# A change to a kernel

A Trainium2 kernel in raw Bass. Each change is traced through the code before it is run; then its result is given, and at the end why.

## The inputs

From the reference program:

~~~python
kernel_name = 'mk_vit_tower_cls_d2_tok_img768_r4_572872'
~~~

The reference program's inputs, by name, type and shape:

~~~text
x: float32 [32, 3, 112, 112]
cls_tok: float32 [1, 1, 192]
L0_tok_W: float32 [192, 768]
L0_attn_V_w: float32 [16, 192]
L0_attn_U_w: float32 [192, 16]
L0_attn_E1_w: float32 [64, 192]
L0_attn_E1_b: float32 [64]
L0_attn_E2_w: float32 [3, 64]
L0_attn_E2_b: float32 [3]
L0_attn_a_base: float32 [192]
L0_attn_a_delta: float32 [192]
L0_attn_C_w: float32 [192, 192]
L0_attn_G_w: float32 [192, 192]
L0_attn_G_b: float32 [192]
L0_ffn_Wg: float32 [192, 8]
L0_ffn_W1: float32 [8, 192, 768]
L0_ffn_b1: float32 [8, 768]
L0_ffn_W2: float32 [8, 768, 192]
L0_ffn_b2: float32 [8, 192]
L1_attn_Wqr: float32 [192, 192]
L1_attn_Wqi: float32 [192, 192]
L1_attn_Wkr: float32 [192, 192]
L1_attn_Wki: float32 [192, 192]
L1_attn_Wv: float32 [192, 192]
L1_ffn_enc_w: float32 [192, 64]
L1_ffn_enc_b: float32 [64]
L1_ffn_sw_w: float32 [64, 8]
L1_ffn_sw_b: float32 [8]
L1_ffn_w1: float32 [8, 192, 64]
L1_ffn_b1: float32 [8, 64]
L1_ffn_w2: float32 [8, 64, 192]
L1_ffn_b2: float32 [8, 192]
~~~

## The kernel

This version passes the check below. Parts that the changes do not touch are left out, as marked.

~~~python
from contextlib import ExitStack
import concourse.bass as bass
from concourse import mybir
ALU = mybir.AluOpType
ACT = mybir.ActivationFunctionType
AX = mybir.AxisListType
F32 = mybir.dt.float32
I32 = mybir.dt.int32
P = 128
B, T, D = 32, 50, 192
FG = 96
HALF = 64
CB = 8
CT = CB * T
CW = CB * HALF
TILES = CB // 2
CHUNKS = B // CB
NT = B // 2
KC = 6
E = 8
# ... lines 21 to 24 left out
HEADS, DH = 12, 16
HG = 3
EPS = 1e-5
HW = 2 * T
# ... lines 29 to 31 left out
MOE_TILES = 2 * B * T // P + E - 1
TABLE = MOE_TILES + 4
# ... lines 34 to 39 stand in the diff
OFF = 1e18
def build(nc, A, out):
    with ExitStack() as ctx:
        here = [SBUF_START]
        def sb(name, shape, dt=F32):
            size = 4
            for n in shape[1:]:
                size *= n
            t = nc.alloc_sbuf_tensor_at(name, shape, dt, offset=here[0])
            here[0] += -(-size // 32) * 32
            return t
        def sem(name):
            return ctx.enter_context(nc.semaphore(name))
# ... lines 53 to 56 left out
        ps = ctx.enter_context(nc.psum_tensor("ps", [P, 8, 512], F32))
# ... lines 58 to 77 left out
        def two(name, shape, dt=F32):
            return [sb(f"{name}{u}", shape, dt) for u in range(2)]
        stats = two("stats", [P, TILES, 6])
        meanvar = two("meanvar", [P, TILES, 2])
        rstd = two("rstd", [P, TILES])
        x_tok = two("x_tok", [P, TILES, D])
        xT = two("xT", [FG + E, 2, CW])
        h = sb("h", [P, NT, D])
        ramp = sb("ramp", [P, TABLE])
# ... lines 87 to 91 left out
        row_index = sb("row_index", [P, 1])
        in_first = sb("in_first", [P, 1])
        in_second = sb("in_second", [P, 1])
        valid = sb("valid", [P, 1])
        skip = sb("skip", [P, 1])
        region = sb("region", [P, E])
# ... lines 98 to 102 left out
        best = two("best", [P, TILES])
        second_exp = two("second_exp", [P, TILES])
        rank = two("rank", [P, TILES, E])
        others = two("others", [P, TILES, E])
        chosen = two("chosen", [P, TILES + 1, E])
        row_of = two("row_of", [P, TILES, E])
        row_sum = two("row_sum", [P, 2, TILES])
# ... lines 110 to 120 stand in the diff
        n_tiles = sb("n_tiles", [P, E])
        ones_e = sb("ones_e", [P, E])
        tiles_to = sb("tiles_to", [P, E])
        tile_expert = sb("tile_expert", [P, TABLE])
        tiles_behind = sb("tiles_behind", [P, TABLE])
        live = sb("live", [P, TABLE])
        tile_row = sb("tile_row", [P, TABLE])
        load_row = sb("load_row", [P, TABLE])
# ... lines 129 to 135 stand in the diff
        zT = two("zT", [RE + 16, CW])
        gelu_e = two("gelu_e", [64, CT])
        lam = two("lam", [FG, 2, CW])
        sT = two("sT", [FG, 2, CW])
# ... lines 140 to 146 stand in the diff
        b1 = sb("b1", [P, E, HC])
        w2 = sb("w2", [P, E, HC * D])
# ... lines 149 to 151 left out
        behind = sb("behind", [P, TABLE, E - 1])
        here[0] = shared
        wq = sb("wq", [FG, 2, HG * P])
# ... lines 155 to 163 left out
        tiles_at = here[0]
        s_hidT = two("s_hidT", [P, 4, CW])
# ... lines 166 to 172 stand in the diff
        b1_act_now = two("b1_act_now", [P, HC // 2])
        b1_dve_now = two("b1_dve_now", [P, HC // 2])
        hidT = two("hidT", [P, HC, P])
        ys = two("ys", [P, D])
        here[0] = max(here[0], layer_two_at)
        q = two("q", [P, HG, CW])
        vals = two("vals", [P, CB, HEADS // 2, 2, VW])
# ... lines 180 to 183 left out
        y_first = two("y_first", [P, TILES, D])
        y_second = two("y_second", [P, TILES, D])
        squares = two("squares", [P, HEADS, 2, T])
        sc_max = two("sc_max", [P, TILES * HEADS])
        probsT = two("probsT", [P, HEADS // 2, P])
        inv_sum = two("inv_sum", [P, HEADS])
# ... lines 190 to 193 left out
        s_sum = two("s_sum", [P, TILES])
        s_prob = two("s_prob", [P, TILES])
# ... lines 196 to 203 stand in the diff
        embedded = sem("embedded")
        ident_zero = sem("ident_zero")
# ... lines 206 to 217 left out
        route_step = sem("route_step")
        second_done = sem("second_done")
        chosen_done = sem("chosen_done")
# ... lines 221 to 227 stand in the diff
        null_zero = sem("null_zero")
        tails_zero = sem("tails_zero")
# ... lines 230 to 239 left out
        xs_in = sem("xs_in")
# ... lines 241 to 243 left out
        w1_act_done = sem("w1_act_done")
        w1_dve_done = sem("w1_dve_done")
        hidT_act_done = sem("hidT_act_done")
# ... lines 247 to 253 stand in the diff
        moe_added = sem("moe_added")
# ... lines 255 to 317 left out
        h_done = sem("h_done")
# ... lines 319 to 325 stand in the diff
            return bass.AP(ap.tensor, ap.offset, [list(ap.ap[0]), [0, n], *map(list, ap.ap[1:])])
        def count(cc, u):
            return 2 * cc + u + 1
        def chunk_of(buf, cc, u):
            return buf[:, bass.ds((2 * cc + u) * TILES, TILES), :]
        def tile_of(buf, cc, u, i):
            return buf[:, bass.ds((2 * cc + u) * TILES + i, 1), :].rearrange("p i d -> p (i d)")
        def spread(ap, n):
            return bass.AP(ap.tensor, ap.offset, [*map(list, ap.ap), [0, n]])
# ... lines 335 to 355 left out
        def zero_tails(engine, experts):
            engine.wait_ge(next_rows_done, 1)
            for e in experts:
                row = engine.value_load(next_row_int[0:1, e:e + 1], min_val=0, max_val=NULL_ROW - P)
                engine.dma_start(xs_dram[bass.ds(row, P), :], zeros[:, :]).then_inc(
                    tails_zero if experts[0] == 0 else act_tails_zero, 16)
        with nc.Block() as block:
            @block.sync
            def _(sp):
                def load_patches(c):
                    sp.dma_start(patches[c % 2][:, :, :], A["patches"][c]).then_inc(patches_in[c % 2], 16)
                def load_expert(e):
                    sp.dma_start(w1_low[:, e, :], A["W1_low"][e]).then_inc(w_in, 16)
                    sp.dma_start(w1_high[:, e, :], A["W1_high"][e]).then_inc(w_in, 16)
# ... lines 370 to 377 stand in the diff
                                 A["patches"][0][:, :, 2 * P * half:2 * P * half + 2 * P]
                                 ).then_inc(patches_in[0] if half else first_patches_in, 16)
                sp.wait_ge(cls_zero, 1)
                for row in (0, HALF):
                    sp.dma_start(cls[row:row + 1, :], A["cls"]).then_inc(cls_in, 16)
                load_patches(1)
                for dst, src in loads:
                    sp.dma_start(dst, src).then_inc(load, 16)
# ... lines 386 to 388 left out
                for c in range(2, CHUNKS):
                    sp.wait_ge(patch_done, c - 1)
                    load_patches(c)
                for e in range(E // 2, E):
# ... lines 393 to 398 stand in the diff
                sp.wait_ge(off_done, 1)
                for e in range(E):
                    sp.dma_start(s_w1[FG + e:FG + e + 1, 1, R1 * e:R1 * e + R1], A["s_b1"][e:e + 1, :]).then_inc(late_in, 16)
# ... lines 402 to 408 stand in the diff
                    sp.wait_ge(scattered[u], MOVES * PAIRS)
                for v in range(2):
# ... lines 411 to 430 stand in the diff
                        sp.dma_start(
                            out[CT * c:CT * c + CT, :].rearrange("(i two t) d -> two t i d", two=2, t=T)[half],
                            out_tok[c % 2][HALF * half:HALF * half + T, :, :]).then_inc(out_done, 16)
                sp.wait_ge(out_done, 32 * CHUNKS)
            @block.gpsimd
            def _(pool):
# ... lines 437 to 442 left out
                nc.gpsimd.iota(ramp_int[:, :], [[1, TABLE]], base=0, channel_multiplier=0).then_inc(ramp_done, 1)
# ... lines 444 to 465 left out
                def scatter(u, tiles):
                    for i in tiles:
                        for k in range(2):
                            nc.gpsimd.indirect_dma_start(
                                out=xs_dram[:, :], out_offset=bass.IndirectOffsetOnAxis(ap=rows[u][:, k, i:i + 1], axis=0),
                                in_=x2_tok[u][:, i, :], in_offset=None, bounds_check=ROWS - 1,
                                oob_is_err=False).then_inc(scattered[u], 16)
                for u in range(2):
                    inverse_deviation(0, u, count(0, u))
                for pair in range(PAIRS):
# ... lines 476 to 479 left out
                    pool.wait_ge(rows_done, count(pair, 0))
                    scatter(0, range(TILES - 1))
                    if pair < PAIRS - 1:
                        inverse_deviation(0, 1, count(pair + 1, 1))
                    scatter(0, range(TILES - 1, TILES))
                    pool.wait_ge(rows_done, count(pair, 1))
                    scatter(1, range(TILES))
                for u in range(2):
                    pool.wait_ge(scattered[u], MOVES * PAIRS)
                pool.wait_ge(table_done, 1)
                for u in range(2):
# ... lines 491 to 520 stand in the diff
            def _(pe):
                def turn(norm, u, banks, n):
                    pe.wait_ge(x_done[norm], n)
                    for g in range(2):
                        for i in range(TILES):
                            mm = pe.transpose(ps[0:FG, banks + g, P * i:P * i + P],
                                              (x2_tok if norm == 1 else x_tok)[u][:, i, FG * g:FG * g + FG],
                                              ident[:, :])
                        mm.then_inc(xT_in_psum[norm], 1)
                def group_there(norm, n, g):
                    pe.wait_ge(xT_done[norm], 2 * n - 1 + g)
                pe.wait_ge(first_load, 16)
                X = [0, 4]
                Y = [2, 6]
                def embed(pair, u, tiles=range(TILES)):
                    if pair or u:
                        pe.wait_ge(patches_in[u], 16 * pair + 16)
                    else:
                        pe.wait_ge(first_patches_in, 16)
                    if pair:
                        pe.wait_ge(tanh_g_done, count(pair - 1, u))
# ... lines 542 to 679 left out
                for cc in range(PAIRS):
# ... lines 681 to 716 left out
                    def scores(t):
                        u, i = divmod(t, TILES)
                        if t < 2:
                            pe.wait_ge(kk_act_done, 2 * count(cc, t))
# ... lines 721 to 728 stand in the diff
                                                   kk[u][32 * r:32 * r + 32, j, 2 * i + b, :, :],
                                                   start=True, stop=True)
                        mm.then_inc(scores_in_psum, 1)
                    normed(0)
                    queries_keys(0, range(HG))
# ... lines 734 to 741 left out
                    for t in range(2 * TILES + 1):
                        if t < 2 * TILES:
# ... lines 744 to 751 left out
                            for pr in range(HEADS // 2):
                                h0 = HEADS * i + 2 * pr
                                mm = pe.transpose(ps[:, W[t % 2] + pr // 3, P * (pr % 3):P * (pr % 3) + P],
                                                  sc[u][:, h0:h0 + 2, :].rearrange("p h k -> p (h k)"), ident[:, :])
                            mm.then_inc(pT_in_psum, 1)
                        if t >= 1:
                            u, i = divmod(t - 1, TILES)
                            slot = (t - 1) % 2
                            pe.wait_ge(pT_act_done, 8 * cc + t)
# ... lines 761 to 768 stand in the diff
                            mm.then_inc(ctx_in_psum, 1)
# ... lines 770 to 814 left out
            def _(act):
# ... lines 816 to 823 left out
                X = [0, 4]
                Y = [2, 6]
                for cc in range(PAIRS):
# ... lines 827 to 832 left out
                    for u in range(2):
                        act.wait_ge(bu_done, 2 * cc + u + 1)
                        for g in range(2):
                            last = nc.scalar.activation(seqs(lam[u][:, g, :]), packed(ps[0:FG, X[u] + g, 0:CT]),
# ... lines 837 to 839 left out
                        for g in range(2):
                            last = nc.scalar.activation(seqs(lam[u][:, g, :]), seqs(lam[u][:, g, :]),
# ... lines 842 to 871 left out
                with act.Fori(0, MOE_TILES // 2) as tt:
                    for v in range(2):
# ... lines 874 to 876 left out
                        for m in range(3):
                            last = nc.scalar.activation(hidT[v][:, m, :], ps[:, 4 + 2 * v, P * m:P * m + P],
# ... lines 879 to 886 left out
                for cc in range(PAIRS):
# ... lines 888 to 891 left out
                    def low_values(u):
                        act.wait_ge(v_in_psum, count(cc, u))
                        for bank in range(2):
                            last = nc.scalar.copy(
# ... lines 896 to 960 left out
            def _(dve):
                X = [0, 4]
                Y = [2, 6]
                nc.vector.memset(cls[:, :], 0.0).then_inc(cls_zero, 1)
                for u in range(2):
                    nc.vector.memset(lam[u][:, :, :], 0.0)
                    nc.vector.memset(zT[u][RE:RE + 16, :], 0.0)
# ... lines 968 to 974 stand in the diff
                nc.vector.tensor_copy(ramp[:, :], ramp_int[:, :]).then_inc(ramp_copied, 1)
                dve.wait_ge(ramp_copied, 1)
                nc.vector.tensor_scalar(in_first[:, :], row_index[:, :], float(T), None, ALU.is_lt)
                nc.vector.tensor_scalar(in_second[:, :], row_index[:, :], float(HALF), None, ALU.is_ge).then_inc(ramp_copied, 1)
                dve.wait_ge(ramp_copied, 2)
                nc.vector.scalar_tensor_tensor(in_second[:, :], row_index[:, :], float(HALF + T), in_second[:, :],
                                               ALU.is_lt, ALU.mult).then_inc(ramp_copied, 1)
                dve.wait_ge(ramp_copied, 3)
# ... lines 983 to 988 stand in the diff
                nc.vector.tensor_scalar(next_row[:, :], ramp[:, 0:E], float(SLOTS), None, ALU.mult)
                for u in range(2):
                    last = nc.vector.memset(chosen[u][:, TILES, :], 0.0)
                last.then_inc(const_done, 1)
# ... lines 993 to 999 stand in the diff
                nc.vector.tensor_scalar(half_e2_b[:, :], e2_b[:, :], 0.5, None, ALU.mult).then_inc(lam_coef_done, 1)
                dve.wait_ge(tanh_done, 1)
                nc.vector.tensor_scalar(lam_scale[:, :], tanh_delta[:, :], 0.25, None, ALU.mult).then_inc(lam_coef_done, 1)
                nc.vector.scalar_tensor_tensor(lam_mid[:, :], tanh_delta[:, :], 0.5, a_base[:, :], ALU.mult,
                                               ALU.add).then_inc(lam_mid_done, 1)
                dve.wait_ge(lam_mid_done, 1)
                nc.vector.tensor_scalar(lam_bias[:, :], lam_mid[:, :], 0.5, None, ALU.mult).then_inc(lam_coef_done, 1)
                def norm_stats(norm, u, src, n):
                    for i in range(TILES):
                        last = nc.vector.bn_stats(stats[u][:, i, :], src(i))
                    last.then_inc(stats_done[norm], 1)
                    dve.wait_ge(stats_done[norm], n)
                    for i in range(TILES):
                        last = nc.vector.bn_aggr(meanvar[u][:, i, :], stats[u][:, i, :])
                    last.then_inc(var_done[norm], 1)
# ... lines 1015 to 1021 stand in the diff
                    n = count(pair, u)
                    def src(i):
                        return h_plus_x[u][:, i, :]
                    dve.wait_ge(patch_done, n)
                    nc.vector.tensor_tensor(tok(h_plus_x[u]), tokv(X[u]), spread_tiles(cls[:, :]),
                                            ALU.add).then_inc(embedded, 1)
# ... lines 1028 to 1031 left out
                    nc.vector.tensor_tensor(h_plus_x[u][:, :, :], h_plus_x[u][:, :, :], x_tok[u][:, :, :],
                                            ALU.add).then_inc(hx_done, 1)
# ... lines 1034 to 1036 left out
                for cc in range(PAIRS):
                    if cc == PAIRS - 1:
                        nc.vector.memset(s_w1[FG:FG + E, 1, :], -OFF).then_inc(off_done, 1)
                    for u in range(2):
                        n = 2 * cc + u + 1
                        dve.wait_ge(tanh_lam_done, n)
                        for g in range(2):
                            last = nc.vector.tensor_scalar(seqs(lam[u][:, g, :]), seqs(lam[u][:, g, :]), 0.5, 0.5,
                                                           ALU.mult, ALU.add)
                        last.then_inc(lam_done, 1)
                        dve.wait_ge(lam_done, n)
                        dve.wait_ge(bu_done, n)
                        for g in range(2):
                            last = nc.vector.tensor_tensor_scan(sT[u][:, g, :], lam[u][:, g, :], ps[0:FG, Y[u] + g, :],
                                                                0.0, ALU.mult, ALU.add)
                        last.then_inc(scan_done, 1)
                    for u in range(2):
# ... lines 1054 to 1056 left out
                        nc.vector.scalar_tensor_tensor(gelu_y[u][:, :, :], tanh_g[u][:, :, :], 1.0, gelu_y[u][:, :, :],
                                                       ALU.add, ALU.mult).then_inc(gated_done, 1)
                        dve.wait_ge(gated_done, n)
                        dve.wait_ge(hx_done, n)
                        nc.vector.scalar_tensor_tensor(h[:, bass.ds((2 * cc + u) * TILES, TILES), :],
                                                       gelu_y[u][:, :, :], 0.5, h_plus_x[u][:, :, :],
                                                       ALU.mult, ALU.add).then_inc(h_done, 1)
                        dve.wait_ge(h_done, n)
# ... lines 1065 to 1070 stand in the diff
                        k = ROW_STEPS * (2 * cc + u)
                        got = ps[:, Y[u], 64:64 + TILES * E].rearrange("p (i e) -> p i e", e=E)
                        dve.wait_ge(ranks_in_psum, n)
                        nc.vector.tensor_tensor(row_of[u][:, :, :], got, repeat(next_row[:, :], TILES),
                                                ALU.add).then_inc(row_step, 1)
                        dve.wait_ge(row_step, k + 1)
                        nc.vector.tensor_tensor(next_row[:, :], ps[:, Y[u], 64 + TILES * E:64 + (TILES + 1) * E],
                                                next_row[:, :], ALU.add).then_inc(row_step, 1)
                        nc.vector.tensor_tensor(rank[u][:, :, :], chunk_of(all_first, cc, u), row_of[u][:, :, :],
                                                ALU.mult).then_inc(row_step, 1)
                        nc.vector.tensor_tensor(others[u][:, :, :], chunk_of(all_second, cc, u), row_of[u][:, :, :],
                                                ALU.mult).then_inc(row_step, 1)
                        dve.wait_ge(row_step, k + 4)
                        nc.vector.tensor_reduce(row_sum[u][:, 0, :], rank[u][:, :, :], AX.X, ALU.add)
# ... lines 1085 to 1093 stand in the diff
                        k = ROUTE_STEPS * (2 * cc + u)
                        if u == 1 and cc == PAIRS - 1:
                            rows_of(0)
                        dve.wait_ge(logits_in_psum, n)
                        nc.vector.tensor_reduce(r_max[u][:, :], got, AX.X, ALU.max).then_inc(route_step, 1)
                        dve.wait_ge(route_step, k + 1)
                        nc.vector.tensor_tensor(r_shift[u][:, :, :], got, spread(r_max[u][:, :], E),
                                                ALU.subtract).then_inc(r_shifted, 1)
                        first, second = chunk_of(all_first, cc, u), chunk_of(all_second, cc, u)
                        gates = chunk_of(all_gates, cc, u)
                        dve.wait_ge(r_shifted, n)
                        nc.vector.scalar_tensor_tensor(rank[u][:, :, :], r_shift[u][:, :, :], TIE,
# ... lines 1106 to 1114 stand in the diff
                        nc.vector.scalar_tensor_tensor(others[u][:, :, :], first, -2.0, r_exp[u][:, :, :],
                                                       ALU.mult, ALU.add).then_inc(route_step, 1)
                        nc.vector.tensor_reduce(r_sum[u][:, :], r_exp[u][:, :, :], AX.X, ALU.add).then_inc(route_step, 1)
                        dve.wait_ge(route_step, k + 5)
                        nc.vector.tensor_reduce(second_exp[u][:, :], others[u][:, :, :], AX.X, ALU.max).then_inc(route_step, 1)
                        dve.wait_ge(route_step, k + 6)
                        nc.vector.reciprocal(gates[:, :, 0], r_sum[u][:, :]).then_inc(route_step, 1)
                        dve.wait_ge(route_step, k + 7)
                        nc.vector.tensor_tensor(rank[u][:, :, :], others[u][:, :, :], spread(second_exp[u][:, :], E),
                                                ALU.is_equal).then_inc(route_step, 1)
                        dve.wait_ge(route_step, k + 8)
                        nc.vector.tensor_tensor(gates[:, :, 1], second_exp[u][:, :], gates[:, :, 0], ALU.mult)
                        dve.wait_ge(route_step, k + 9)
                        nc.vector.tensor_tensor(rank[u][:, :, :], rank[u][:, :, :], repeat(expert_rank[:, :], TILES),
                                                ALU.mult).then_inc(route_step, 1)
                        dve.wait_ge(route_step, k + 10)
                        nc.vector.tensor_reduce(best[u][:, :], rank[u][:, :, :], AX.X, ALU.max).then_inc(route_step, 1)
                        dve.wait_ge(route_step, k + 11)
# ... lines 1133 to 1144 left out
                def linked(ins):
                    steps[0] += 1
                    ins.then_inc(table_step, 1)
                    dve.wait_ge(table_step, steps[0])
# ... lines 1149 to 1165 left out
                linked(nc.vector.scalar_tensor_tensor(load_row[:, :], tile_row[:, :], -float(NULL_ROW), live[:, :],
                                                      ALU.add, ALU.mult))
                nc.vector.tensor_scalar(load_row_int[:, :], load_row[:, :], float(NULL_ROW), None, ALU.add)
                nc.vector.tensor_copy(tile_expert_int[:, :], tile_expert[:, :]).then_inc(table_done, 1)
                dve.wait_ge(table_done, 1)
                dve.wait_ge(w_in, WEIGHTS)
                for v in range(2):
                    e = dve.value_load(tile_expert_int[0:1, v:v + 1], min_val=0, max_val=E - 1)
# ... lines 1174 to 1186 stand in the diff
                    nc.vector.tensor_copy(high_now[v][:, :], w1_high[:, bass.ds(e, 1), :].rearrange("p e n -> p (e n)")
                                          ).then_inc(w1_dve_done, 1)
                with dve.Fori(0, MOE_TILES // 2) as tt:
                    for v in range(2):
                        dve.wait_ge(ys_in_psum, YSP0 + 2 * tt + v - 1)
                        dve.wait_ge(hid_in_psum, 2 * tt + v + 1)
                        dve.wait_ge(w1_dve_done, 2 * tt + v + 1)
                        for m in range(3):
                            last = nc.vector.tensor_scalar(hidT[v][:, 3 + m, :], ps[:, 5 + 2 * v, P * m:P * m + P],
                                                           b1_dve_now[v][:, m:m + 1], 0.0, ALU.add, ALU.max)
# ... lines 1197 to 1205 stand in the diff
                                                ALU.add).then_inc(ys_done, 1)
                dve.wait_ge(ys_in_psum, YSP0 + MOE_TILES)
                dve.wait_ge(vals_zero, 1)
                for u in range(2):
                    nc.vector.memset(vals[u][0:HALF, :, :, 0, DH:VW], 1.0)
                    nc.vector.memset(vals[u][HALF:P, :, :, 1, DH:VW], 1.0)
                    nc.vector.memset(xeT[u][0:R1, :], 0.0)
                    nc.vector.memset(xeT[u][R1:R1 + 1, :], 1.0)
                    nc.vector.memset(sc[u][:, :, T:HALF], 0.0)
# ... lines 1215 to 1228 stand in the diff
                                tile_of(h, pair, u, i), ALU.mult, ALU.add)
                        last.then_inc(added, 1)
                        dve.wait_ge(added, count(pair, u))
                    norm_stats(2, u, lambda i: tile_of(h, pair, u, i), count(pair, u))
                def start(pair):
                    add_experts(pair, 0)
                    norm_apply(2, 0, lambda i: tile_of(h, pair, 0, i), count(pair, 0))
# ... lines 1236 to 1238 left out
                for cc in range(PAIRS):
# ... lines 1240 to 1244 left out
                    def high_values(u):
                        dve.wait_ge(v_in_psum, count(cc, u))
                        for bank in range(2):
                            last = nc.vector.tensor_copy(
# ... lines 1249 to 1340 left out
                    for u in range(2):
# ... lines 1342 to 1346 left out
                        for i in range(TILES):
                            last = nc.vector.scalar_tensor_tensor(
# ... lines 1349 to 1415 left out
~~~

## The check

Each version is built for the chip and then run in the instruction-level simulator with its race detector on. The run must end, and the outputs must be finite and agree with the reference within bounds. A version can fail by a data race, a semaphore race, a deadlock, NaN or inf, wrong values, a read of memory that it has not written, or a refusal by the build. The simulator fills memory that was never written with NaN and refuses most reads of bytes that still belong to an earlier tile.

## Change 1, to the kernel above

~~~diff
--- before.py
+++ after.py
@@ -34,6 +34,8 @@
 MOST_TILES = SLOTS // P - 1
 NULL_ROW = E * SLOTS
 ROWS = NULL_ROW + P
+ROW = D + 2
+Y_ROWS = NT * P
 SKIP = float(1 << 20)
 SBUF_START = 16512
 TIE = -2.0 ** -25
@@ -110,11 +112,11 @@
         rows = two("rows", [P, 2, TILES], I32)
         all_first = sb("all_first", [P, NT, E])
         all_second = sb("all_second", [P, NT, E])
-        all_rows = sb("all_rows", [P, 2, NT])
-        row_move = sb("row_move", [P, 2, NT])
-        moved = sb("moved", [P, E])
-        y_sum = sb("y_sum", [P, 2, NT])
-        y_rows = sb("y_rows", [P, 2, NT], I32)
+        place = sb("place", [P, NT])
+        second_part = sb("second_part", [P, 1])
+        y_place = two("y_place", [P, 1])
+        y_place_now = two("y_place_now", [P, 1], I32)
+        is_second = two("is_second", [P, 1])
         all_gates = sb("all_gates", [P, NT, 2])
         counts = sb("counts", [P, E])
         steps128 = sb("steps128", [P, MOST_TILES])
@@ -129,7 +131,7 @@
         tile_expert_int = sb("tile_expert_int", [P, TABLE], I32)
         load_row_int = sb("load_row_int", [P, TABLE], I32)
         next_row_int = sb("next_row_int", [P, E], I32)
-        zeros = sb("zeros", [P, D])
+        zeros = sb("zeros", [P, ROW])
         shared = here[0]
         patches = two("patches", [P, KC, CW])
         h_plus_x = two("h_plus_x", [P, TILES, D])
@@ -140,7 +142,7 @@
         gelu_at = here[0]
         gelu_y = two("gelu_y", [P, TILES, D])
         tanh_g = two("tanh_g", [P, TILES, D])
-        x2_tok = two("x2_tok", [P, TILES, D])
+        x2_tok = two("x2_tok", [P, TILES, ROW])
         experts_at = here[0]
         w1_low = sb("w1_low", [P, E, HID])
         w1_high = sb("w1_high", [P, E, HID // 2])
@@ -166,7 +168,7 @@
         out_tok = two("out_tok", [P, TILES, D])
         layer_two_at = here[0]
         here[0] = tiles_at
-        xs = two("xs", [P, D + HALF])
+        xs = two("xs", [P, D + HALF + 2])
         xsT = two("xsT", [P, 2, P])
         low_now = two("low_now", [P, HID])
         high_now = two("high_now", [P, HID // 2])
@@ -196,8 +198,8 @@
         s_rank = two("s_rank", [P, TILES, E])
         s_best = two("s_best", [P, TILES])
         s_onehot = two("s_onehot", [P, TILES, E])
-        xs_dram = nc.dram_tensor("xs_dram", (ROWS, D), F32, kind="Internal").ap()
-        ys_dram = nc.dram_tensor("ys_dram", (MOE_TILES * P, D), F32, kind="Internal").ap()
+        xs_dram = nc.dram_tensor("xs_dram", (ROWS, ROW), F32, kind="Internal").ap()
+        ys_dram = nc.dram_tensor("ys_dram", (2 * Y_ROWS, D), F32, kind="Internal").ap()
         first_load = sem("first_load")
         load = sem("load")
         cls_in = sem("cls_in")
@@ -221,7 +223,10 @@
         ranks_in_psum = sem("ranks_in_psum")
         rows_done = sem("rows_done")
         off_done = sem("off_done")
-        y_rows_done = sem("y_rows_done")
+        place_done = sem("place_done")
+        is_second_done = sem("is_second_done")
+        y_place_done = sem("y_place_done")
+        y_place_now_done = sem("y_place_now_done")
         ramp_copied = sem("ramp_copied")
         row_step = sem("row_step")
         scattered = [sem("scattered0"), sem("scattered1")]
@@ -247,7 +252,8 @@
         hidT_dve_done = sem("hidT_dve_done")
         ys_in_psum = sem("ys_in_psum")
         ys_done = sem("ys_done")
-        ys_stored = sem("ys_stored")
+        ys_stored = [sem("ys_stored0"), sem("ys_stored1")]
+        ys_free = sem("ys_free")
         vals_zero = sem("vals_zero")
         gathered = [[sem(f"gathered_{name}{u}") for u in range(2)] for name in ("first", "second")]
         first_added = sem("first_added")
@@ -319,7 +325,7 @@
         tanh_done = sem("tanh_done")
         out_done = sem("out_done")
         PAIRS = CHUNKS // 2
-        STORED0, YS0, YSP0 = 16, 2, 2
+        FREE0, YS0, YSP0 = 2, 2, 2
         MOVES = 2 * TILES * 16
         ROUTE_STEPS, ROW_STEPS = 11, 5
         def repeat(ap, n):
@@ -370,8 +376,8 @@
                     sp.dma_start(w2[:, e, :], A["W2"][e]).then_inc(w_in, 16)
                     sp.dma_start(b2[:, e, :], A["b2"][e].to_broadcast([P, D])).then_inc(w_in, 16)
                 def load_rows(v, row):
-                    sp.dma_start(xs[v][:, 0:D], xs_dram[bass.ds(row, P), :]).then_inc(xs_in, 16)
-                    sp.dma_start(xs[v][:, D:D + HALF], xs_dram[bass.ds(row, P), P:D]).then_inc(xs_in, 16)
+                    sp.dma_start(xs[v][:, 0:D], xs_dram[bass.ds(row, P), 0:D]).then_inc(xs_in, 16)
+                    sp.dma_start(xs[v][:, D:D + HALF + 2], xs_dram[bass.ds(row, P), P:ROW]).then_inc(xs_in, 16)
                 sp.dma_start(w_tok[:, :, :], A["w_tok"]).then_inc(first_load, 16)
                 for half in range(2):
                     sp.dma_start(patches[0][:, :, 2 * P * half:2 * P * half + 2 * P],
@@ -393,6 +399,8 @@
                     load_expert(e)
                 sp.wait_ge(const_done, 1)
                 sp.dma_start(xs_dram[NULL_ROW:NULL_ROW + P, :], zeros[:, :]).then_inc(null_zero, 16)
+                sp.dma_start(ys_dram[:, :].rearrange("(s t) d -> s t d", t=HALF)[:, T:HALF, :],
+                             repeat(zeros[0:2 * Y_ROWS // HALF, 0:D], HALF - T)).then_inc(null_zero, 16)
                 sp.wait_ge(patch_done, CHUNKS)
                 for dst, src in late_loads:
                     sp.dma_start(dst, src).then_inc(late_in, 16)
@@ -402,7 +410,7 @@
                 zero_tails(sp, range(E // 2))
                 sp.wait_ge(table_done, 1)
                 loads_of = [sp.value_load(load_row_int[0:1, v:v + 1], min_val=0, max_val=ROWS - P) for v in range(2)]
-                sp.wait_ge(null_zero, 16)
+                sp.wait_ge(null_zero, 32)
                 sp.wait_ge(tails_zero, 16 * (E // 2))
                 sp.wait_ge(act_tails_zero, 16 * (E // 2))
                 for u in range(2):
@@ -411,20 +419,31 @@
                     load_rows(v, loads_of[v])
                 for v in range(2):
                     sp.wait_ge(xsT_in_psum, v + 1)
+                    sp.wait_ge(y_place_done, v + 1)
                     row = sp.value_load(load_row_int[0:1, v + 2:v + 3], min_val=0, max_val=ROWS - P)
                     load_rows(v, row)
                 with sp.Fori(0, MOE_TILES // 2) as tt:
                     for v in range(2):
                         sp.wait_ge(xsT_in_psum, 2 * tt + v + 3)
+                        sp.wait_ge(y_place_done, 2 * tt + v + 3)
                         row = sp.value_load(load_row_int[0:1, bass.ds(2 * tt + 4 + v, 1)], min_val=0, max_val=ROWS - P)
                         load_rows(v, row)
-                    for v in range(2):
-                        sp.wait_ge(ys_done, YS0 + 2 * tt + v + 1)
-                        sp.dma_start(ys_dram[bass.ds((2 * tt + v) * P, P), :], ys[v][:, :]).then_inc(ys_stored, 16)
-                sp.wait_ge(ys_stored, STORED0 + 16 * MOE_TILES)
+                for v in range(2):
+                    sp.wait_ge(ys_stored[v], 8 * MOE_TILES)
                 sp.wait_ge(w1_act_done, MOE_TILES + 2)
                 sp.wait_ge(w1_dve_done, MOE_TILES + 2)
                 sp.wait_ge(xs_in, 32 * TABLE)
+                def load_ys(c):
+                    for k in range(2):
+                        first = k * Y_ROWS + c * TILES * P
+                        sp.dma_start((y_first, y_second)[k][c % 2][:, :, :],
+                                     ys_dram[first:first + TILES * P, :].rearrange("(i p) d -> p i d", p=P)
+                                     ).then_inc(gathered[k][c % 2], 16)
+                for c in range(2):
+                    load_ys(c)
+                for c in range(2, CHUNKS):
+                    sp.wait_ge(moe_added, c - 1)
+                    load_ys(c)
                 for c in range(CHUNKS):
                     sp.wait_ge(out_ready, c + 1)
                     for half in range(2):
@@ -491,30 +510,20 @@
                     nc.gpsimd.memset(q[u][:, :, :], 0.0)
                     last = nc.gpsimd.memset(vals[u][:, :, :, :, :], 0.0)
                 last.then_inc(vals_zero, 1)
-                def fetch(pair, u, k):
-                    for i in range(TILES):
-                        t = (2 * pair + u) * TILES + i
+                for tt in range(MOE_TILES // 2):
+                    for v in range(2):
+                        pool.wait_ge(y_place_now_done, 2 * tt + v + 1)
+                        pool.wait_ge(ys_done, YS0 + 2 * tt + v + 1)
                         nc.gpsimd.indirect_dma_start(
-                            out=(y_first, y_second)[k][u][:, i, :], out_offset=None, in_=ys_dram[:, :],
-                            in_offset=bass.IndirectOffsetOnAxis(ap=y_rows[:, k, t:t + 1], axis=0),
-                            bounds_check=MOE_TILES * P - 1, oob_is_err=False).then_inc(gathered[k][u], 16)
-                pool.wait_ge(y_rows_done, 1)
-                pool.wait_ge(ys_stored, STORED0 + 16 * MOE_TILES)
-                pool.wait_ge(w1_act_done, MOE_TILES + 2)
-                pool.wait_ge(w1_dve_done, MOE_TILES + 2)
-                fetch(0, 0, 0)
-                fetch(0, 0, 1)
-                fetch(0, 1, 0)
+                            out=ys_dram[:, :], out_offset=bass.IndirectOffsetOnAxis(ap=y_place_now[v][:, 0:1], axis=0),
+                            in_=ys[v][:, :], in_offset=None, bounds_check=2 * Y_ROWS - 1,
+                            oob_is_err=False).then_inc(ys_stored[v], 16)
+                    for v in range(2):
+                        pool.wait_ge(ys_stored[v], 16 * tt + 16)
+                        pool.sem_inc(ys_free, 1)
                 for pair in range(PAIRS):
                     inverse_deviation(2, 0, count(pair, 0))
-                    if pair == 0:
-                        fetch(0, 1, 1)
                     inverse_deviation(2, 1, count(pair, 1))
-                    if pair < PAIRS - 1:
-                        for u in range(2):
-                            pool.wait_ge(moe_added, count(pair, u))
-                            fetch(pair + 1, u, 0)
-                            fetch(pair + 1, u, 1)
                     for u in range(2):
                         inverse_deviation(3, u, count(pair, u))
             @block.tensor
@@ -721,8 +730,8 @@
                             pe.wait_ge(kk_dve_done, count(cc, t))
                         else:
                             pe.wait_ge(squares_done, 8 * cc + t - 1)
-                        for b in range(2):
-                            for j in range(HG):
+                        for j in range(HG):
+                            for b in range(2):
                                 for r in range(4):
                                     mm = pe.matmul(ps[HALF * b:HALF * b + HALF, W[t % 2] + r, HW * j:HW * j + HW],
                                                    q[u][32 * r:32 * r + 32, j, P * i + HALF * b:P * i + HALF * b + HALF],
@@ -761,8 +770,8 @@
                             pe.wait_ge(pT_dve_done, 8 * cc + t)
                             if t >= 3:
                                 pe.wait_ge(ctx_scaled, 8 * cc + t - 2)
-                            for b in range(2):
-                                for pr in range(HEADS // 2):
+                            for pr in range(HEADS // 2):
+                                for b in range(2):
                                     mm = pe.matmul(ps[HALF * b:HALF * b + HALF, W[slot] + 2, 2 * VW * pr:2 * VW * pr + 2 * VW],
                                                    probsT[slot][:, pr, HALF * b:HALF * b + HALF],
                                                    vals[u][:, 2 * i + b, pr, :, :], start=True, stop=True)
@@ -968,7 +977,9 @@
                     nc.vector.memset(xT[u][0:FG, :, :], 0.0)
                     last = nc.vector.memset(xT[u][FG:FG + 1, :, :], 1.0)
                 last.then_inc(pads_done, 1)
-                nc.vector.memset(zeros[:, :], 0.0)
+                nc.vector.memset(zeros[:, 0:D], 0.0)
+                nc.vector.memset(zeros[:, D:ROW], SKIP)
+                nc.vector.memset(second_part[:, :], float(Y_ROWS))
                 nc.vector.memset(ones_e[:, :], 1.0)
                 dve.wait_ge(ramp_done, 2)
                 nc.vector.tensor_copy(row_index[:, :], row_index_int[:, :])
@@ -983,6 +994,9 @@
                 nc.vector.tensor_tensor(valid[:, :], in_first[:, :], in_second[:, :], ALU.add).then_inc(ramp_copied, 1)
                 dve.wait_ge(ramp_copied, 4)
                 nc.vector.tensor_scalar(skip[:, :], valid[:, :], -SKIP, SKIP, ALU.mult, ALU.add)
+                nc.vector.tensor_scalar(place[:, :], ramp[:, 0:NT], float(P), None, ALU.mult).then_inc(ramp_copied, 1)
+                dve.wait_ge(ramp_copied, 5)
+                nc.vector.tensor_scalar(place[:, :], place[:, :], row_index[:, 0:1], None, ALU.add).then_inc(place_done, 1)
                 nc.vector.tensor_scalar(expert_rank[:, :], ramp[:, 0:E], -1.0, float(E), ALU.mult, ALU.add)
                 nc.vector.tensor_scalar(steps128[:, :], ramp[:, 0:MOST_TILES], float(P), None, ALU.mult)
                 nc.vector.tensor_scalar(region[:, :], ramp[:, 0:E], float(SLOTS), None, ALU.mult)
@@ -993,7 +1007,7 @@
                 dve.wait_ge(later_done, 1)
                 nc.vector.tensor_scalar(every[:, :], every[:, :], valid[:, 0:1], None, ALU.mult)
                 nc.vector.tensor_scalar(later[:, :], later[:, :], valid[:, 0:1], None, ALU.mult).then_inc(rank_maps_done, 1)
-                for started, at in ((ys_stored, STORED0), (ys_done, YS0),
+                for started, at in ((ys_free, FREE0), (ys_done, YS0),
                                     (ys_in_psum, YSP0)):
                     dve.sem_inc(started, at)
                 dve.wait_ge(load, LOADED)
@@ -1015,7 +1029,7 @@
                 def norm_apply(norm, u, src, n):
                     dve.wait_ge(rstd_done[norm], n)
                     for i in range(TILES):
-                        last = nc.vector.tensor_scalar((x2_tok if norm == 1 else x_tok)[u][:, i, :], src(i), meanvar[u][:, i, 0:1],
+                        last = nc.vector.tensor_scalar((x2_tok if norm == 1 else x_tok)[u][:, i, 0:D], src(i), meanvar[u][:, i, 0:1],
                                                        rstd[u][:, i:i + 1], ALU.subtract, ALU.mult)
                     last.then_inc(x_done[norm], 1)
                 def embedded_norm(pair, u):
@@ -1065,6 +1079,8 @@
                         norm_stats(1, u, lambda i: tile_of(h, cc, u, i), n)
                         if cc:
                             dve.wait_ge(scattered[u], MOVES * cc)
+                        dve.wait_ge(place_done, 1)
+                        nc.vector.tensor_copy(x2_tok[u][:, :, D], place[:, bass.ds((2 * cc + u) * TILES, TILES)])
                         norm_apply(1, u, lambda i: tile_of(h, cc, u, i), n)
                     def rows_of(u):
                         n = count(cc, u)
@@ -1085,9 +1101,7 @@
                         nc.vector.tensor_reduce(row_sum[u][:, 1, :], others[u][:, :, :], AX.X, ALU.add).then_inc(row_step, 1)
                         dve.wait_ge(row_step, k + 5)
                         nc.vector.tensor_scalar(rows[u][:, :, :], row_sum[u][:, :, :], valid[:, 0:1], skip[:, 0:1],
-                                                ALU.mult, ALU.add)
-                        nc.vector.tensor_scalar(all_rows[:, :, bass.ds((2 * cc + u) * TILES, TILES)], row_sum[u][:, :, :],
-                                                valid[:, 0:1], skip[:, 0:1], ALU.mult, ALU.add).then_inc(rows_done, 1)
+                                                ALU.mult, ALU.add).then_inc(rows_done, 1)
                     for u in range(2):
                         n = count(cc, u)
                         got = ps[:, Y[u], 0:TILES * E].rearrange("p (i e) -> p i e", e=E)
@@ -1106,9 +1120,9 @@
                                                        repeat(expert_rank[:, :], TILES),
                                                        ALU.is_ge, ALU.mult).then_inc(route_step, 1)
                         dve.wait_ge(route_step, k + 2)
-                        nc.vector.tensor_reduce(best[u][:, :], rank[u][:, :, :], AX.X, ALU.max).then_inc(route_step, 1)
+                        nc.vector.tensor_reduce(x2_tok[u][:, :, D + 1], rank[u][:, :, :], AX.X, ALU.max).then_inc(route_step, 1)
                         dve.wait_ge(route_step, k + 3)
-                        nc.vector.tensor_tensor(first, rank[u][:, :, :], spread(best[u][:, :], E),
+                        nc.vector.tensor_tensor(first, rank[u][:, :, :], spread(x2_tok[u][:, :, D + 1], E),
                                                 ALU.is_equal).then_inc(route_step, 1)
                         dve.wait_ge(route_step, k + 4)
                         dve.wait_ge(r_exp_done, n)
@@ -1174,13 +1188,16 @@
                     nc.vector.tensor_copy(b1_dve_now[v][:, :], b1[:, bass.ds(e, 1), 3:6].rearrange("p e m -> p (e m)"))
                     nc.vector.tensor_copy(high_now[v][:, :], w1_high[:, bass.ds(e, 1), :].rearrange("p e n -> p (e n)")
                                           ).then_inc(w1_dve_done, 1)
-                linked(nc.vector.tensor_tensor(moved[:, :], tiles_to[:, :], n_tiles[:, :], ALU.subtract))
-                linked(nc.vector.scalar_tensor_tensor(moved[:, :], moved[:, :], float(P), region[:, :], ALU.mult, ALU.subtract))
-                for k, onehot in enumerate((all_first, all_second)):
-                    linked(nc.vector.tensor_tensor(onehot[:, :, :], onehot[:, :, :], repeat(moved[:, :], NT), ALU.mult))
-                    linked(nc.vector.tensor_reduce(row_move[:, k, :], onehot[:, :, :], AX.X, ALU.add))
-                linked(nc.vector.tensor_tensor(y_sum[:, :, :], all_rows[:, :, :], row_move[:, :, :], ALU.add))
-                nc.vector.tensor_scalar(y_rows[:, :, :], y_sum[:, :, :], valid[:, 0:1], None, ALU.mult).then_inc(y_rows_done, 1)
+                def next_place(v, tile, n):
+                    nc.vector.tensor_scalar(is_second[v][:, :], xs[v][:, D + HALF + 1:D + HALF + 2], tile_expert[:, tile],
+                                            float(E), ALU.add, ALU.not_equal).then_inc(is_second_done, 1)
+                    dve.wait_ge(is_second_done, n)
+                    nc.vector.scalar_tensor_tensor(y_place[v][:, :], is_second[v][:, :], second_part[:, 0:1],
+                                                   xs[v][:, D + HALF:D + HALF + 1], ALU.mult,
+                                                   ALU.add).then_inc(y_place_done, 1)
+                dve.wait_ge(xs_in, 64)
+                for v in range(2):
+                    next_place(v, slice(v, v + 1), v + 1)
                 def next_w1(v, tile):
                     e = dve.value_load(tile_expert_int[0:1, tile], min_val=0, max_val=E - 1)
                     nc.vector.tensor_copy(b1_dve_now[v][:, :], b1[:, bass.ds(e, 1), 3:6].rearrange("p e m -> p (e m)"))
@@ -1197,9 +1214,15 @@
                         last.then_inc(hidT_dve_done, 1)
                         dve.wait_ge(hidT_dve_done, 2 * tt + v + 1)
                         next_w1(v, bass.ds(2 * tt + 2 + v, 1))
+                    dve.wait_ge(ys_free, FREE0 + 2 * tt)
+                    dve.wait_ge(xs_in, 64 * tt + 128)
+                    for v in range(2):
+                        dve.wait_ge(y_place_done, 2 * tt + v + 1)
+                        nc.vector.tensor_copy(y_place_now[v][:, :], y_place[v][:, :]).then_inc(y_place_now_done, 1)
+                        dve.wait_ge(y_place_now_done, 2 * tt + v + 1)
+                        next_place(v, bass.ds(2 * tt + 2 + v, 1), 2 * tt + v + 3)
                     for v in range(2):
                         e = dve.value_load(tile_expert_int[0:1, bass.ds(2 * tt + v, 1)], min_val=0, max_val=E - 1)
-                        dve.wait_ge(ys_stored, 32 * tt + 16)
                         dve.wait_ge(ys_in_psum, YSP0 + 2 * tt + v + 1)
                         nc.vector.tensor_tensor(ys[v][:, :], ps[:, 2 * v + 1, 0:D],
                                                 b2[:, bass.ds(e, 1), :].rearrange("p e d -> p (e d)"),
@@ -1215,14 +1238,16 @@
                 dve.wait_ge(xsT_done, MOE_TILES + 2)
                 dve.wait_ge(w1_act_done, MOE_TILES + 2)
                 dve.wait_ge(w1_dve_done, MOE_TILES + 2)
-                dve.wait_ge(ys_stored, STORED0 + 16 * MOE_TILES)
+                dve.wait_ge(xs_in, 32 * TABLE)
+                for v in range(2):
+                    dve.wait_ge(ys_stored[v], 8 * MOE_TILES)
                 for u in range(2):
                     last = nc.vector.memset(s_hidT[u][:, :, :].rearrange("p m (s t) -> p (m s) t", t=HALF)[:, :, T:HALF], 0.0)
                 last.then_inc(late_const, 1)
                 W = [0, 4]
                 def add_experts(pair, u):
                     for out_of, gate, added in ((y_first, 0, first_added), (y_second, 1, moe_added)):
-                        dve.wait_ge(gathered[gate][u], MOVES // 2 * (pair + 1))
+                        dve.wait_ge(gathered[gate][u], 16 * (pair + 1))
                         for i in range(TILES):
                             last = nc.vector.scalar_tensor_tensor(
                                 tile_of(h, pair, u, i), out_of[u][:, i, :], tile_of(all_gates, pair, u, i)[:, gate:gate + 1],
~~~

### Trace

1. Hunks in order.
- `ROW` = 194, `Y_ROWS` = 16·128 = 2048.
- `all_rows`…`y_rows` go; `place`, `second_part`, `y_place`, `y_place_now` (I32), `is_second` come.
- `zeros` and `x2_tok` widen to 194; `xs` to 258.
- `xs_dram` is (ROWS, 194); `ys_dram` is (4096, 192).
- Semaphores `place_done`, `is_second_done`, `y_place_done`, `y_place_now_done`, `ys_stored[0..1]`, `ys_free`; `FREE0` = 2.
- SP: `load_rows` carries columns 192 and 193; a pad fill of `ys_dram`; `null_zero` wait 32; `y_place_done` waits; the `ys` store goes; `load_ys` comes.
- Pool: `fetch` is replaced by an indirect scatter of `ys[v]`.
- PE: the loop order changes in the score and context matmuls.
- DVE: memsets, `place`, the start value of `ys_free`, `0:D` in `norm_apply`, columns D and D+1 of `x2_tok`, `next_place`, loop and tail waits, `gathered` count.

2. Numbers: PAIRS = 2, TILES = 4, MOE_TILES = 3200//128 + 7 = 32, TABLE = 36, 16 trips. `load_rows` runs 2+2+32 = 36 times at 32 each, 1152 = `32 * TABLE`.

3. Values in the scatter. `place` = 128·tile + partition, 0..2047. Column 193 holds the best rank, 8 − e_first, given `expert_rank` = 8 − e. `is_second` = (rank + `tile_expert` ≠ 8), which is 0 in the first expert's tile and 1 in the second's. `xs` column 192+j is DRAM column 128+j, so `xs` column 256 is `place` and 257 is the rank. Null and tail rows carry SKIP in both, giving an index of at least 2^20, above `bounds_check` 4095 with `oob_is_err=False`. Valid indices are unique per DMA, because each token has one row per choice. Pad rows 50..63 of each 64-row group are filled from `zeros[0:64, 0:D]` repeated 14 times; dim 0 stays the partition, and shapes [64,14,192] match. Every row that `load_ys` reads therefore has a writer.

4. Is the pad fill ordered? It follows `sp.wait_ge(const_done, 1)`, which the DVE raises after the `zeros` memsets. `null_zero` is awaited only at 32, the total of both DMAs. The `xs` loads, the Pool scatter and `load_ys` all come after that wait.

5. `place` and `x2_tok`. `place` is written and incremented to `ramp_copied` 5, awaited, then updated with `place_done`. The copy into column D follows `wait_ge(scattered[u], MOVES * cc)` and `place_done`, and precedes the increments of `x_done` and `rows_done`. Column D+1 is written in routing after the same `scattered` wait and read after `route_step` k+3; the scatter waits `rows_done`. The PE transposes read columns 0..191 only.

6. Is `xs[v]` overwritten before `next_place` reads it? The prologue waits `xs_in` ≥ 64. SP issues tiles 2 and 3 only after `y_place_done` v+1, which comes after that wait, so 64 can only mean tiles 0 and 1. Trip 0 waits 128 and raises `y_place_done` to 3, 4, which SP needs for tiles 4 and 5. Trip 15 waits 1088 (tiles up to 33), with `y_place_done` ending at 34 = 2·15+1+3. These waits are unambiguous. The PE's waits on `xs_in` are left out.

7. `y_place` and `y_place_now`. The copy waits `y_place_done` 2tt+v+1; `next_place` overwrites `y_place[v]` after `y_place_now_done`. `is_second[v]` is rewritten after the same `y_place_done` wait covers its last reader. `y_place_now[v]` and `ys[v]` must not be rewritten before the scatter of the previous trip has read them; that rests on `dve.wait_ge(ys_free, FREE0 + 2 * tt)`.

8. `ys_free` by hand. The DVE adds 2 at the start. In trip tt Pool waits `ys_stored[v]` ≥ 16tt+16 and adds 1 per slot, reaching 2+2(tt+1). The DVE in trip 1 waits 4, in trip 15 waits 32, and the final value is 34. Could value 2 come from Pool rather than from the DVE? Pool's first increment needs `y_place_now_done`, which the DVE issues after its own wait for 2, so it cannot. The increment is a bare `pool.sem_inc`. The Trainium skill, "PSUM — Partial Sum Buffer", warns that a sequencer increment does not signal completion of earlier engine instructions. Here it follows a wait on the DMA's full count, and the Trainium skill, "DMA: Bandwidth & Descriptors", gives that count as the completion signal. Each `ys_stored[v]` has one DMA in flight, as the next needs `ys_done`, which needs `ys_free`. Totals are 16·16 = 256 = `8 * MOE_TILES`.

9. Deadlock? In trip tt the DVE waits `xs_in` for tiles 2tt+2 and 2tt+3. SP loads them after `xsT_in_psum` 2tt+1, 2tt+2 and `y_place_done` 2tt+1, 2tt+2. Those transposes precede `hid_in_psum` for tiles 2tt and 2tt+1, already awaited in the trip, and `y_place_done` came from trip tt−1. Pool needs `y_place_now_done` and `ys_done` of trip tt, both raised by the DVE after `ys_free` of trip tt−1. No cycle forms.

10. `load_ys`. It follows both `ys_stored` totals, both `w1_*_done` waits and `xs_in`, a superset of the Pool waits removed ahead of the first `fetch` except `y_rows_done`, whose data is gone. Chunk c = 2·pair+u starts at row 512c, matching `place`. Chunks 2 and 3 wait `moe_added` 1 and 2, the counts of chunks 0 and 1, so `gathered` at 16 then 32 is unambiguous. SP then waits `out_ready` 1; the loads of chunks 2 and 3 are issued earlier and need only pair 0's additions.

11. Aliasing. `xs` grows by 2·8 bytes, padded to 1056 each (+64 in all), so later tiles shift. The `s_hidT` memset over `tiles_at` gains `wait_ge(xs_in, 32 * TABLE)` and both `ys_stored` waits. `here[0] = max(here[0], layer_two_at)` keeps `q`, `vals` and `y_first` beyond the expert tiles. `x2_tok` grows by 64 bytes and moves `experts_at`; lines 149–151 and 155–163 are left out. The removed tensors free more than the new ones take.

12. Scores. With j outer, the order is b, then r, with bank `W + r` and partitions 64b. Row tile r always writes its own bank, so different row tiles still never share a bank. The two values of b sit in different quadrants. Every matmul has `start=True, stop=True` on its own columns, so cleared bits lose no partial sum. The context matmuls use the full 128 rows and one bank, split by column tile, also as single groups. `then_inc` stays on the last matmul, and the Trainium skill, "TensorE: Matmul & The Clock Gate", states that matmuls end in program order.

13. Operands. `next_place` takes two fp32 pointer operands from SBUF on all 128 partitions; `tile_expert[:, tile]` with a register slice in the loop is the one new form. `tile_expert` is written before `table_done`. The fp32 to I32 copy handles values below 2^24.

14. Forecast. No fault follows from the printed lines. The riskiest new access is the DVE's rewrite of `y_place_now[v]` and `ys[v]` while Pool's scatter reads them, closed by `dve.wait_ge(ys_free, FREE0 + 2 * tt)` behind `pool.wait_ge(ys_stored[v], 16 * tt + 16)`. Residual risks rank as a race in left-out aliased regions, then a build refusal of the register-sliced scalar or the repeated-source DMA. A pass is expected.

Verdict before the run: it passes the check (chance of passing: 66 in 100).

### Result

The version passed the check. It also gave the right result on a Trainium2 chip.

## Why change 1 passed

A near version read memory that it had not written, or went out of bounds:

~~~text
RuntimeError: Attempt to read data for sbuf tensor y_first0_206 (id: 163) accessed memory that's potentially conflicting with
  - w2_163 (line 50, 
~~~

From that version to this one:

~~~diff
--- before.py
+++ after.py
@@ -400,4 +400,6 @@
                 sp.wait_ge(const_done, 1)
                 sp.dma_start(xs_dram[NULL_ROW:NULL_ROW + P, :], zeros[:, :]).then_inc(null_zero, 16)
+                sp.dma_start(ys_dram[:, :].rearrange("(s t) d -> s t d", t=HALF)[:, T:HALF, :],
+                             repeat(zeros[0:2 * Y_ROWS // HALF, 0:D], HALF - T)).then_inc(null_zero, 16)
                 sp.wait_ge(patch_done, CHUNKS)
                 for dst, src in late_loads:
@@ -409,5 +411,5 @@
                 sp.wait_ge(table_done, 1)
                 loads_of = [sp.value_load(load_row_int[0:1, v:v + 1], min_val=0, max_val=ROWS - P) for v in range(2)]
-                sp.wait_ge(null_zero, 16)
+                sp.wait_ge(null_zero, 32)
                 sp.wait_ge(tails_zero, 16 * (E // 2))
                 sp.wait_ge(act_tails_zero, 16 * (E // 2))
@@ -434,10 +436,8 @@
                 def load_ys(c):
                     for k in range(2):
-                        for half in range(2):
-                            first = k * Y_ROWS + c * TILES * P
-                            sp.dma_start(
-                                (y_first, y_second)[k][c % 2][HALF * half:HALF * half + T, :, :],
-                                ys_dram[first:first + TILES * P, :].rearrange("(i p) d -> p i d", p=P)[HALF * half:HALF * half + T]
-                            ).then_inc(gathered[k][c % 2], 16)
+                        first = k * Y_ROWS + c * TILES * P
+                        sp.dma_start((y_first, y_second)[k][c % 2][:, :, :],
+                                     ys_dram[first:first + TILES * P, :].rearrange("(i p) d -> p i d", p=P)
+                                     ).then_inc(gathered[k][c % 2], 16)
                 for c in range(2):
                     load_ys(c)
@@ -1248,5 +1248,5 @@
                 def add_experts(pair, u):
                     for out_of, gate, added in ((y_first, 0, first_added), (y_second, 1, moe_added)):
-                        dve.wait_ge(gathered[gate][u], 32 * (pair + 1))
+                        dve.wait_ge(gathered[gate][u], 16 * (pair + 1))
                         for i in range(TILES):
                             last = nc.vector.scalar_tensor_tensor(
~~~

It holds because every byte that `add_experts` reads has a writer under its own name. That function reads `out_of[u][:, i, :]` on all 128 partitions, while tokens occupy only 0..49 and 64..113. `y_first` and `y_second` are allocated over the space after `here[0] = shared`, where `w2` lay.

The near version loaded only `[HALF * half:HALF * half + T, :, :]`, so partitions 50..63 and 114..127 of `y_first0` were never written and still belonged to `w2`. Its message names that pair, `y_first0_206` and `w2_163`; the reader is likely `add_experts`. The rule comes from the check as stated and from the message: most reads of bytes that still belong to an earlier tile are refused. Before the change, `fetch` wrote `[u][:, i, :]` on all partitions.

Here `load_ys` writes `[:, :, :]` in one DMA per slot, hence `16 * (pair + 1)`. That load also reads the 14 pad rows of each of the 64 groups of `ys_dram`, which the scatter never names. The fill from `zeros[0:2 * Y_ROWS // HALF, 0:D]`, awaited by `sp.wait_ge(null_zero, 32)`, writes them. The full load without that fill was not run.

The trace in hindsight. One sentence of step 11 is false as worded: `here[0] = max(here[0], layer_two_at)` keeps `y_first` beyond the tiles laid out from `tiles_at`, `xs` to `ys`, but not beyond all expert tiles, since the message shows `y_first0` over `w2`. Step 3 decided the DRAM side: every row that `load_ys` reads has a writer, and step 4 ordered the fill. The SBUF side was missed: steps 10 and 11 never asked whether `y_first` lies over `w2`, nor noted that the 128-partition load covers what `add_experts` reads. Step 14 named the `ys_free` chain as the riskiest access instead. Steps 6 and 11 rested on left-out lines: the PE's `xs_in` waits and the allocations after `w2`. The result settles the doubts on the register-sliced scalar and the repeated-source DMA, both built, and no race was reported in the aliased regions.

To carry over. When a gather that wrote all partitions is replaced by a plain load into a tile allocated over an earlier tile, check that the load covers every partition its reader touches, pad partitions included. Then check that each DRAM row it reads has a writer ordered before it.
